# A change to a kernel

A Trainium2 kernel in Tile for eight cores. Each change is traced through the code before it is run; then its result is given, and at the end why.

## The inputs

From the reference program:

~~~python
kernel_name = 'mk_xattn_seq_d1_seqx_r2_b31990'
~~~

The reference program's inputs, by name, type and shape, before any split over the cores:

~~~text
x: bfloat16 [4, 2048, 512]
ctx_768: bfloat16 [4, 77, 384]
L0_xattn_W_text: bfloat16 [512, 512]
L0_xattn_b_text: bfloat16 [512]
L0_xattn_W_audio: bfloat16 [384, 512]
L0_xattn_b_audio: bfloat16 [512]
L0_xattn_W_out: bfloat16 [512, 512]
L0_xattn_b_out: bfloat16 [512]
L0_xattn_g1: bfloat16 [512]
L0_xattn_beta1: bfloat16 [512]
L0_xattn_g2: bfloat16 [512]
L0_xattn_beta2: bfloat16 [512]
L0_xattn_g_out: bfloat16 [512]
L0_xattn_beta_out: bfloat16 [512]
~~~

## The kernel

This version passes the check below.

~~~python
import numpy as np
from concourse import mybir
from concourse.libnrt import get_dma_mask_from_physical, PhysicalAddress
from concourse.replica_groups import logical_to_physical_core_id
ET = mybir.EngineType
ALU = mybir.AluOpType
ACTF = mybir.ActivationFunctionType
AX = mybir.AxisListType
BF = mybir.dt.bfloat16
F32 = mybir.dt.float32
XP = [(0, 1), (1, 1), (2, 2), (4, 2), (6, 2)]
NT = 8
S = 77
EPS = 1e-5
SCALE = float(1.0 / np.sqrt(np.float32(512)))
GROUPS = [(1, 2, 3), (4, 5, 6, 7)]
ORDER = """
warm_mm_512:P warm_mm_512:P warm_mm_256:P warm_mm_256:P ctxT_mm:P warm_mm_512:P ctxT_ev:D vba_mm:P xT_mm_0:P aT_0:P
warm_mm_128:P xT_ev_0:D aT_1:P warm_mm_128:P vba_ev:D aT_2:P warm_mm_256:P warm_mm_256:P vvT:D vr_mm:P mu:P
t_mm01_0:P vr_ev:D d:D b2:P t_mm23_0:P gg:D dsq:A b3:D xT_mm_1:P m0:G tT_ev_0:D q:P var:P xT_ev_1:A b4:G rk1:A
sq_0:D t_mm01_1:P rk2:A mc:D sa_0:P vs_mm:P t_mm23_1:P m:G va_0:D vs_ev:D r1a_0:A vw_mm_0:P gbb:D tT_ev_1:A sc_0:P
c:P b5:P u_0:D r1b_0:A cr:D vw_mm_1:P sq_1:A b6:D xT_mm_2:P vw_mm_2:P s2_0:D sc_1:P mx_0:D xT_ev_2:D vw_mm_3:P
ex_0:A va_1:D xT_mm_3:P vw_ev:D dg_0:A eT_mm_0:P t_mm01_2:P r1a_1:A eq_0:A eT_ev_0:D r1b_1:A res_0:P xT_ev_3:A
s2_1:D h_mm_0:P t_mm23_2:P mx_1:D bn_0:D ex_1:A xT_mm_4:P tT_ev_2:A eT_mm_1:P ag_0:D t_mm01_3:P dg_1:D y1_0:D
r2a_0:A t_mm23_3:P r2b_0:A sq_2:A eT_ev_1:D ya_0:D res_1:P xT_ev_4:A sc_2:P y2_0:D tT_ev_3:A h_mm_1:P eq_1:D va_2:D
xT_mm_5:P bn_1:D r1a_2:A t_mm01_4:P r1b_2:A sq_3:A xT_mm_6:P s2_2:D t_mm23_4:P ag_1:D mx_2:D r2a_1:A y1_1:D ex_2:A
sc_3:P r2b_1:A xT_ev_5:A eT_mm_2:P dg_2:D ya_1:D res_2:P eT_ev_2:A va_3:D eq_2:A y2_1:D tT_ev_4:A h_mm_2:P xT_mm_7:P
r1a_3:A bn_2:D t_mm01_5:P r1b_3:A sq_4:A s2_3:D t_mm23_5:P ag_2:D mx_3:D r2a_2:A y1_2:D sc_4:P ex_3:A r2b_2:A
xT_ev_6:A eT_mm_3:P dg_3:D ya_2:D res_3:P eT_ev_3:A va_4:D tT_ev_5:A y2_2:D h_mm_3:P t_mm01_6:P eq_3:A r1a_4:A
bn_3:D r1b_4:A t_mm23_6:P sq_5:A s2_4:D ag_3:D mx_4:D r2a_3:A sc_5:P y1_3:D ex_4:A r2b_3:A tT_ev_6:A eT_mm_4:P
dg_4:D ya_3:D res_4:P eT_ev_4:A va_5:D xT_ev_7:A y2_3:D h_mm_4:P eq_4:D r1a_5:A bn_4:D t_mm01_7:P r1b_5:A sq_6:A
t_mm23_7:P s2_5:D ag_4:D mx_5:D r2a_4:A y1_4:D sc_6:P ex_5:A r2b_4:A dg_5:A eT_mm_5:P va_6:D ya_4:D eq_5:A r1a_6:A
res_5:P eT_ev_5:D y2_4:D r1b_6:A h_mm_5:P tT_ev_7:A s2_6:D bn_5:D sq_7:A ag_5:D mx_6:D sc_7:P r2a_5:A y1_5:D ex_6:A
r2b_5:A dg_6:A va_7:D eT_mm_6:P ya_5:D r1a_7:A eT_ev_6:D res_6:P eq_6:A y2_5:D r1b_7:A h_mm_6:P s2_7:D bn_6:D ag_6:D
mx_7:D r2a_6:A y1_6:D ex_7:A r2b_6:A dg_7:A eT_mm_7:P ya_6:D eT_ev_7:A res_7:P y2_6:D h_mm_7:P eq_7:D bn_7:D ag_7:D
y1_7:D r2a_7:A r2b_7:A ya_7:D y2_7:D
""".split()
def input_shard_spec():
    return {
        "x": (("core_a", "core_b"), "hbm", None),
        "ctx_768": (("core_a", "core_b"), None, None),
    }
def kernel(tc, ins, outs):
    nc = tc.nc
    out = outs[0]
    xv = ins["x"][:, :, :].rearrange("a (p j) d -> p (a j) d", p=128)
    ov = out[:, :, :].rearrange("b (h p j) d -> p (b h) j d", h=2, p=128)
    def vec(name):
        return ins["L0_xattn_" + name]
    with (
        tc.sbuf_pool(name="const", bufs=1) as cp,
        tc.sbuf_pool(name="work", bufs=NT) as wp,
        tc.psum_pool(name="ps_x", bufs=2) as ps_x,
        tc.psum_pool(name="ps_t", bufs=2) as ps_t,
        tc.psum_pool(name="ps_s", bufs=2) as ps_s,
        tc.psum_pool(name="ps_h", bufs=2) as ps_h,
        tc.manual_schedule(engines={ET.PE, ET.Activation, ET.DVE, ET.Pool, ET.SP}),
    ):
        ident = cp.tile([128, 128], BF, name="ident")
        nc.vector.memset(ident[:], 1.0)
        nc.gpsimd.affine_select(ident[:], ident[:], pattern=[[-1, 128]], base=0, channel_multiplier=1, compare_op=ALU.is_equal, fill=0.0)
        warm = cp.tile([128, 512], BF, name="warm")
        nc.vector.memset(warm[:], 0.0)
        inv = cp.tile([128, 128], BF, name="inv")
        nc.vector.memset(inv[:], 1.0 / 512)
        ones = cp.tile([128, 128], BF, name="ones")
        nc.vector.memset(ones[:], 1.0)
        epst = cp.tile([128, 1], F32, name="epst")
        nc.vector.memset(epst[:], EPS)
        m = cp.tile([128, 4, 80], BF, name="m")
        nc.vector.memset(m[:, :, 77:78], 1.0 / 512)
        nc.vector.memset(m[:, :, 78:79], -1.0 / 512)
        bmx = cp.tile([128, S], BF, name="bmx")
        ctx = cp.tile([S, 384], BF, name="ctx")
        wa = [cp.tile([128, 512], BF, name=f"wa{c}") for c in range(3)]
        wt = [cp.tile([128, 2, 512], BF, name=f"wt{c}") for c in range(2)]
        wo = cp.tile([128, 4, 512], BF, name="wo")
        vba = cp.tile([4, 128], BF, name="vba")
        vr = cp.tile([12, 128], BF, name="vr")
        vs = cp.tile([4, 128], BF, name="vs")
        bo = cp.tile([S, 512], BF, name="bo")
        gob = cp.tile([128, 2, 512], BF, name="gob")
        xp = [cp.tile([128, n, 512], BF, name=f"x{i}") for i, (_, n) in enumerate(XP)]
        def load_x(i):
            j, n = XP[i]
            nc.sync.dma_start(out=xp[i][:], in_=xv[:, j : j + n, :])
        def rows(name):
            return vec(name)[:].rearrange("(c p) -> c p", c=4)
        nc.sync.dma_start(out=ctx[:], in_=ins["ctx_768"][0, :, :])
        load_x(0)
        for c in range(3):
            nc.sync.dma_start(out=wa[c][:], in_=vec("W_audio")[c * 128 : (c + 1) * 128, :])
        for c in range(2):
            nc.sync.dma_start(out=wt[c][:], in_=vec("W_text")[c * 256 : (c + 1) * 256, :].rearrange("(c p) h -> p c h", p=128))
        load_x(1)
        nc.sync.dma_start(out=wo[:], in_=vec("W_out")[:, :].rearrange("(c p) h -> p c h", p=128))
        load_x(2)
        nc.sync.dma_start(out=bo[:], in_=vec("b_out")[None, :].broadcast_to([S, 512]))
        for i, n in enumerate(("g_out", "beta_out")):
            nc.sync.dma_start(out=gob[:, i, :], in_=vec(n)[None, :].broadcast_to([128, 512]))
        for i in range(3, len(XP)):
            load_x(i)
        nc.gpsimd.dma_start(out=vba[:], in_=rows("b_audio"))
        for t, i, n in ((vr, 0, "g1"), (vr, 1, "g2"), (vr, 2, "b_text"), (vs, 0, "beta1")):
            nc.gpsimd.dma_start(out=t[4 * i : 4 * i + 4, :], in_=rows(n))
        nc.scalar.preload_act_table_set("natural_log_exp_and_others")
        def W(c, lo=0, hi=512):
            return wt[c // 2][:, c % 2, lo:hi]
        x_of = {j + q: xp[i][:, q, :] for i, (j, n) in enumerate(XP) for q in range(n)}
        mine = [cp.tile([128, 512], BF, name=f"mine{j}") for j in range(NT)]
        recv = [cp.tile([128, 7, 512], BF, name=f"recv{j}") for j in range(NT)]
        T = [dict() for _ in range(NT)]
        def work(j, name, shape, dt):
            T[j][name] = wp.tile(shape, dt, name=name)
            return T[j][name][:]
        def ps(pool, name, dt=F32):
            return pool.tile([128, 512 if dt == F32 else 1024], dt, name=name)
        def eng(e):
            return {"D": nc.vector, "G": nc.gpsimd}[e]
        def copy(e, dst, src):
            (nc.scalar.copy if e == "A" else nc.vector.tensor_copy)(dst, src)
        def mm(dst, lhsT, rhs, first=False, last=False):
            nc.tensor.matmul(dst, lhsT, rhs, start=first, stop=last, skip_group_check=True)
        def ln(dst, var, bias):
            nc.scalar.activation(dst, var, ACTF.Ln, bias=bias)
        def exph(dst, src):
            nc.scalar.activation(dst, src, ACTF.Exp, scale=-0.5)
        def blk(t, n=128):
            return t[:].rearrange("p (k s) -> p k s", k=4)[:, :, :n]
        ctxT = cp.tile([128, 3, S], BF, name="ctxT")
        baT = cp.tile([128, 4], BF, name="baT")
        vvT = cp.tile([128, 4, S], BF, name="vvT")
        d = cp.tile([128, 4, S], BF, name="d")
        dsq = cp.tile([128, 4, S], BF, name="dsq")
        m0 = cp.tile([128, 4, S], BF, name="m0")
        mc = cp.tile([128, 4, S], BF, name="mc")
        vT = cp.tile([128, 4, 4], BF, name="vT")
        gg = cp.tile([128, 4], F32, name="gg")
        ggm = cp.tile([128, 4], BF, name="ggm")
        bg = cp.tile([128, 4], BF, name="bg")
        bgf = cp.tile([128, 4], F32, name="bgf")
        rk = cp.tile([128, S], F32, name="rk")
        cr = cp.tile([128, S], F32, name="cr")
        vw = cp.tile([S, 512], BF, name="vw")
        bm = cp.tile([128, 1], F32, name="bm")
        bc = cp.tile([128, 4], F32, name="bc")
        bsq = cp.tile([128, 4], BF, name="bsq")
        bcn = cp.tile([128, 4], BF, name="bcn")
        epsb = cp.tile([128, 1], F32, name="epsb")
        P = {}
        def col(v, k):
            return v[:, k : k + 1].broadcast_to([128, 128])
        def wide(v, n=S):
            return v.unsqueeze(2).broadcast_to([128, 4, n])
        def rep(v):
            return v.unsqueeze(1).broadcast_to([128, 4, S])
        def ctxT_mm(e):
            P["ctx"] = ps(ps_x, "xT_ps", BF)
            for c in range(3):
                nc.tensor.transpose(P["ctx"][:, c * 128 : c * 128 + S], ctx[:, c * 128 : (c + 1) * 128], ident[:S, :S])
        def ctxT_ev(e):
            copy(e, ctxT[:], P["ctx"][:, :384].rearrange("p (c s) -> p c s", c=3)[:, :, :S])
        def aT(c, e):
            if c == 0:
                P["a"] = ps(ps_t, "t_ps")
            for k in range(4):
                mm(P["a"][:, k * 128 : k * 128 + S], wa[c][:, k * 128 : (k + 1) * 128], ctxT[:, c, :], c == 0 and k == 0, c == 2 and k == 3)
        def vba_mm(e):
            P["ba"] = ps(ps_x, "xT_ps", BF)
            nc.tensor.transpose(P["ba"][:, :4], vba[:], ident[:4, :4])
        def vba_ev(e):
            copy(e, baT[:], P["ba"][:, :4])
        def vvT_(e):
            nc.vector.tensor_tensor(vvT[:], blk(P["a"], S), wide(baT[:]), ALU.add)
        def mu(e):
            P["mq"] = ps(ps_s, "small")
            for k in range(4):
                mm(P["mq"][:, :S], inv[:], vvT[:, k, :], k == 0, k == 3)
        def d_(e):
            nc.vector.tensor_tensor(d[:], vvT[:], rep(P["mq"][:, :S]), ALU.subtract)
        def cols(name, src, k, n):
            def mm_(e):
                P[name] = ps(ps_x, "xT_ps", BF)
                nc.tensor.transpose(P[name][:, : 4 * n], src[:], ident[: 4 * n, : 4 * n])
            def ev_(e):
                copy(e, vT[:, k : k + n].rearrange("p a b -> p (a b)"), P[name][:, : 4 * n])
            return mm_, ev_
        vr_mm, vr_ev = cols("vr", vr, 0, 3)
        vs_mm, vs_ev = cols("vs", vs, 3, 1)
        def gg_(e):
            nc.vector.scalar_tensor_tensor(gg[:], vT[:, 0], SCALE, vT[:, 1], ALU.mult, ALU.mult)
            nc.vector.tensor_scalar(ggm[:], gg[:], 1.0 / 512, None, ALU.mult)
        def gbb(e):
            if e == "G":
                nc.gpsimd.tensor_tensor(bgf[:], vT[:, 3], vT[:, 1], ALU.mult)
                nc.gpsimd.tensor_scalar(bg[:], bgf[:], SCALE, None, ALU.mult)
            else:
                nc.vector.scalar_tensor_tensor(bg[:], vT[:, 3], SCALE, vT[:, 1], ALU.mult, ALU.mult)
        def dsq_(e):
            nc.scalar.activation(dsq[:], d[:], ACTF.Square)
        def q(e):
            for k in range(4):
                mm(P["mq"][:, 128 : 128 + S], col(ggm, k), d[:, k, :], False, k == 3)
        def m0_(e):
            eng(e).tensor_tensor(m0[:], d[:], wide(gg[:]), ALU.mult)
        def var(e):
            P["kv"] = ps(ps_h, "h_ps")
            for k in range(4):
                mm(P["kv"][:, :S], inv[:], dsq[:, k, :], k == 0, k == 3)
        def rk1(e):
            ln(rk[:], P["kv"][:, :S], epst[:])
        def rk2(e):
            exph(rk[:], rk[:])
        def mc_(e):
            nc.vector.tensor_tensor(mc[:], m0[:], rep(P["mq"][:, 128 : 128 + S]), ALU.subtract)
        def c(e):
            for k in range(4):
                mm(P["kv"][:, 128 : 128 + S], col(bg, k), d[:, k, :], False, k == 3)
        def cr_(e):
            nc.vector.tensor_tensor(cr[:], P["kv"][:, 128 : 128 + S], rk[:], ALU.mult)
        def m_(e):
            eng(e).tensor_tensor(m[:, :, :S], mc[:], rep(rk[:]), ALU.mult)
        def vw_mm(k, e):
            if k == 0:
                P["vw"] = ps(ps_h, "h_ps")
            mm(P["vw"][:S], vvT[:, k, :], wo[:, k, :], k == 0, k == 3)
        def vw_ev(e):
            nc.vector.tensor_tensor(vw[:], P["vw"][:S], bo[:], ALU.add)
        def b2(e):
            P["b"] = ps(ps_t, "t_ps")
            mm(P["b"][:, :4], inv[:], vT[:, 2], True)
        def b3(e):
            nc.vector.tensor_reduce(bm[:], P["b"][:, :4], AX.X, ALU.add)
        def b4(e):
            nc.gpsimd.tensor_scalar(bc[:], vT[:, 2], bm[:], None, ALU.subtract)
            nc.gpsimd.tensor_scalar(m[:, :, 79], bc[:], 2.0 / 512, None, ALU.mult)
            nc.gpsimd.tensor_tensor(bsq[:], bc[:], bc[:], ALU.mult)
            nc.gpsimd.tensor_scalar(bcn[:], bc[:], 1.0 / 128, None, ALU.mult)
        def b5(e):
            mm(P["b"][:, 4:8], inv[:], bsq[:])
            for k in range(4):
                mm(P["b"][:, 128 : 128 + S], col(bcn, k), m[:, k, :S], False, k == 3)
        def b6(e):
            nc.vector.tensor_reduce(epsb[:], P["b"][:, 4:8], AX.X, ALU.add)
            nc.vector.tensor_copy(bmx[:], P["b"][:, 128 : 128 + S])
            nc.vector.tensor_scalar(epsb[:], epsb[:], EPS, None, ALU.add)
        def xT_mm(j, e):
            T[j]["xT_ps"] = ps(ps_x, "xT_ps", BF)
            for c in range(4):
                nc.tensor.transpose(T[j]["xT_ps"][:, c * 128 : (c + 1) * 128], x_of[j][:, c * 128 : (c + 1) * 128], ident[:])
        def xT_ev(j, e):
            copy(e, work(j, "xT", [128, 512], BF), T[j]["xT_ps"][:, :512])
        def t_mm(j, c):
            for k in range(4):
                mm(blk(T[j]["t"])[:, k], W(c, k * 128, (k + 1) * 128), blk(T[j]["xT"])[:, c], c == 0 and k == 0, c == 3 and k == 3)
        def t_mm01(j, e):
            T[j]["t"] = ps(ps_t, "t_ps")
            t_mm(j, 0)
            t_mm(j, 1)
        def t_mm23(j, e):
            t_mm(j, 2)
            t_mm(j, 3)
        def tT_ev(j, e):
            t = work(j, "tT", [128, 512], BF)
            if j == 0:
                nc.vector.tensor_tensor(t.rearrange("p (k s) -> p k s", k=4), blk(T[j]["t"]), wide(vT[:, 2], 128), ALU.add)
            else:
                copy(e, t, T[j]["t"][:])
        def sq(j, e):
            t = work(j, "sq", [128, 512], BF)
            if e == "A":
                nc.scalar.activation(t, T[j]["tT"][:], ACTF.Square)
            else:
                nc.vector.tensor_tensor(t, T[j]["tT"][:], T[j]["tT"][:], ALU.mult)
        def sq_sum(j, last):
            for k in range(4):
                mm(T[j]["sm"][:, 79:80], blk(T[j]["sq"])[:, k], inv[:, :1], False, last and k == 3)
        def sa(j, e):
            T[j]["sm"] = ps(ps_s, "small")
            for k in range(4):
                mm(T[j]["sm"][:, 77:79], blk(T[j]["tT"])[:, k], m[:, k, 77:79], k == 0)
            sq_sum(j, False)
        def sc(j, e):
            if j == 0:
                for k in range(4):
                    mm(T[j]["sm"][:, :S], blk(T[j]["tT"])[:, k], mc[:, k, :S], False, k == 3)
            else:
                T[j]["sm"] = ps(ps_s, "small")
                mm(T[j]["sm"][:, :S], ones[:], bmx[:], True)
                for k in range(4):
                    mm(T[j]["sm"][:, :80], blk(T[j]["tT"])[:, k], m[:, k, :])
                sq_sum(j, True)
        def va(j, e):
            sm = T[j]["sm"]
            nc.vector.tensor_scalar(work(j, "r", [128, 1], F32), sm[:, 77:78], sm[:, 78:79], sm[:, 79:80], ALU.mult, ALU.add)
        def r1a(j, e):
            ln(T[j]["r"][:], T[j]["r"][:], epsb[:] if j else epst[:])
        def r1b(j, e):
            exph(T[j]["r"][:], T[j]["r"][:])
        def u(j, e):
            nc.vector.tensor_tensor(work(j, "u", [128, S], F32), T[j]["sm"][:, :S], rk[:], ALU.mult)
        def s2(j, e):
            src = T[j]["sm"][:, :S] if j else T[j]["u"][:]
            nc.vector.scalar_tensor_tensor(work(j, "s2", [128, S], F32), src, T[j]["r"][:], cr[:], ALU.mult, ALU.add)
        def mx(j, e):
            nc.vector.tensor_reduce(work(j, "nmax", [128, 1], F32), T[j]["s2"][:], AX.X, ALU.max, negate=True)
        def ex(j, e):
            nc.scalar.activation(work(j, "e", [128, S], BF), T[j]["s2"][:], ACTF.Exp, bias=T[j]["nmax"][:], accum_out=work(j, "esum", [128, 1], F32))
        def eT_mm(j, e):
            T[j]["eT_ps"] = T[j]["sm"][:S, 256:320].bitcast(BF)
            nc.tensor.transpose(T[j]["eT_ps"], T[j]["e"][:], ident[:])
        def eT_ev(j, e):
            copy(e, work(j, "eT", [S, 128], BF), T[j]["eT_ps"])
        def dg(j, e):
            t = work(j, "dg", [128, 128], BF)
            if e == "A":
                nc.scalar.activation(t, ident[:], ACTF.Copy, scale=T[j]["esum"][:])
            else:
                nc.vector.tensor_scalar(t, ident[:], T[j]["esum"][:], None, ALU.mult)
        def eq(j, e):
            t = work(j, "eq", [128, 1], F32)
            if e == "A":
                nc.scalar.activation(t, T[j]["esum"][:], ACTF.Square, scale=float(EPS**0.5))
            else:
                nc.vector.scalar_tensor_tensor(t, T[j]["esum"][:], T[j]["esum"][:], epst[:], ALU.mult, ALU.mult)
        def res(j, e):
            T[j]["h"] = ps(ps_h, "h_ps")
            mm(T[j]["h"][:], T[j]["dg"][:], x_of[j], True)
        def h_mm(j, e):
            mm(T[j]["h"][:], T[j]["eT"][:], vw[:], False, True)
        def bn(j, e):
            nc.vector.bn_stats(work(j, "bst", [128, 6], F32), T[j]["h"][:])
        def ag(j, e):
            nc.vector.bn_aggr(work(j, "bmv", [128, 2], F32), T[j]["bst"][:])
        def r2a(j, e):
            ln(work(j, "ro", [128, 1], F32), T[j]["bmv"][:, 1:2], T[j]["eq"][:])
        def r2b(j, e):
            exph(T[j]["ro"][:], T[j]["ro"][:])
        def y1(j, e):
            nc.vector.scalar_tensor_tensor(work(j, "z", [128, 512], BF), T[j]["h"][:], T[j]["bmv"][:, 0:1], gob[:, 0, :], ALU.subtract, ALU.mult)
        def ya(j, e):
            t = work(j, "ya", [128, 512], BF)
            if e == "A":
                nc.scalar.activation(t, T[j]["z"][:], ACTF.Copy, scale=T[j]["ro"][:])
            else:
                nc.vector.tensor_scalar(t, T[j]["z"][:], T[j]["ro"][:], None, ALU.mult)
        def y2(j, e):
            eng(e).tensor_tensor(mine[j][:], T[j]["ya"][:], gob[:, 1, :], ALU.add)
        def nm(j, e):
            nc.vector.scalar_tensor_tensor(work(j, "nm", [128, 1], F32), T[j]["bmv"][:, 0:1], -1.0, T[j]["ro"][:], ALU.mult, ALU.mult)
        def z(j, e):
            nc.scalar.activation(work(j, "z", [128, 512], BF), T[j]["h"][:], ACTF.Identity, bias=T[j]["nm"][:], scale=T[j]["ro"][:])
        def zg(j, e):
            eng(e).tensor_tensor(work(j, "zg", [128, 512], BF), T[j]["z"][:], gob[:, 0, :], ALU.mult)
        def o(j, e):
            eng(e).tensor_tensor(mine[j][:], T[j]["zg"][:], gob[:, 1, :], ALU.add)
        P["warm"] = ps(ps_h, "h_ps")
        def warm_mm(n, e):
            mm(P["warm"][:, :n], warm[:, :128], warm[:, :n], True, True)
        steps = dict(locals())
        late = []
        for s in ORDER:
            name, e = s.split(":")
            name, _, j = name.rpartition("_") if name.rpartition("_")[2].isdigit() else (name, "", "")
            f = steps[name + "_"] if name + "_" in steps else steps[name]
            if e == "G" and name in ("y2", "o"):
                late.append((f, int(j), e))
            elif j:
                f(int(j), e)
            else:
                f(e)
        with tc.collective(
            replica_groups=[list(range(8))], shared_outs=[t[:] for t in recv], sems=len(GROUPS) * NT
        ) as cc:
            for arm in tc.SwitchCoreId([ET.Pool, ET.SP], n=256):
                me = arm.logical % 8
                mask = {}
                for r in range(1, 8):
                    src = PhysicalAddress.from_phys(logical_to_physical_core_id(arm.logical - me + r, arm.node_id_4))
                    dst = PhysicalAddress.from_phys(logical_to_physical_core_id(arm.logical - me, arm.node_id_4))
                    mask[r] = get_dma_mask_from_physical(src.phys, dst.phys)
                if me == 0:
                    cc.wait_entry_barrier(synchronizes=[])
                    for j in range(NT):
                        for i, g in enumerate(GROUPS):
                            cc.wait_inc(cc.sems[j * len(GROUPS) + i], sum(mask[r].bit_count() for r in g), acquire=[recv[j][:, g[0] - 1 : g[-1], :]])
                for j in range(NT):
                    for f, jj, e in late:
                        if jj == j:
                            f(j, e)
                    if me == 0:
                        nc.sync.dma_start(out=ov[:, 0, j, :], in_=mine[j][:])
                        for g in GROUPS:
                            nc.sync.dma_start(out=ov[:, g[0] : g[-1] + 1, j, :], in_=recv[j][:, g[0] - 1 : g[-1], :])
                    else:
                        i = [me in g for g in GROUPS].index(True)
                        cc.remote_dma(
                            recv[j][:, me - 1, :],
                            mine[j][:],
                            remote_sem=cc.sems[j * len(GROUPS) + i],
                            pid=dst.pnc,
                            routing_id=dst.rid,
                            dma_engine_mask=mask[me],
                        )
~~~

## The check

Each version is built for the chip and then run in the instruction-level simulator with its race detector on. The run must end, and the outputs must be finite and agree with the reference within bounds. A version can fail by a data race, a semaphore race, a deadlock, NaN or inf, wrong values, a read of memory that it has not written, or a refusal by the build. The simulator fills memory that was never written with NaN and refuses most reads of bytes that still belong to an earlier tile. Tile gives a tile its slot at its first write; tiles of one tag take their slots in the order in which the code first writes them, while other ready work may be reordered; a deadlock over slots is found when the kernel is built. The race detector takes semaphore waits and drains, with what follows from them, as order. Queue order serves between TensorE's matmuls and transposes, except in the row-tile case below; on another engine it does not order a compute instruction's write after an earlier compute instruction's read, whatever the distance. It also counts as data races, when nothing orders them, two engines on one PSUM bank and 32-partition quadrant, reads included; two matmuls from different row tiles of one tiling mode into one bank and quadrant; and two Pool instructions in which different Q7 cores both read or both write the same 16 partitions, the cores being counted from each operand's start partition. A wait on an engine's compute instruction covers its earlier compute instructions. Most reads of SBUF or PSUM bytes last written under another tensor's name are refused, padding included.

## Change 1, to the kernel above

~~~diff
--- before.py
+++ after.py
@@ -10,6 +10,7 @@
 F32 = mybir.dt.float32
 XP = [(0, 1), (1, 1), (2, 2), (4, 2), (6, 2)]
 NT = 8
+PARTS = [(0, 0, 256), (0, 256, 256)] + [(j, 0, 512) for j in range(1, NT)]
 S = 77
 EPS = 1e-5
 SCALE = float(1.0 / np.sqrt(np.float32(512)))
@@ -18,22 +19,21 @@
 warm_mm_512:P warm_mm_512:P warm_mm_256:P warm_mm_256:P ctxT_mm:P warm_mm_512:P ctxT_ev:D vba_mm:P xT_mm_0:P aT_0:P
 warm_mm_128:P xT_ev_0:D aT_1:P warm_mm_128:P vba_ev:D aT_2:P warm_mm_256:P warm_mm_256:P vvT:D vr_mm:P mu:P
 t_mm01_0:P vr_ev:D d:D b2:P t_mm23_0:P gg:D dsq:A b3:D xT_mm_1:P m0:G tT_ev_0:D q:P var:P xT_ev_1:A b4:G rk1:A
-sq_0:D t_mm01_1:P rk2:A mc:D sa_0:P vs_mm:P t_mm23_1:P m:G va_0:D vs_ev:D r1a_0:A vw_mm_0:P gbb:D tT_ev_1:A sc_0:P
-c:P b5:P u_0:D r1b_0:A cr:D vw_mm_1:P sq_1:A b6:D xT_mm_2:P vw_mm_2:P s2_0:D sc_1:P mx_0:D xT_ev_2:D vw_mm_3:P
-ex_0:A va_1:D xT_mm_3:P vw_ev:D dg_0:A eT_mm_0:P t_mm01_2:P r1a_1:A eq_0:A eT_ev_0:D r1b_1:A res_0:P xT_ev_3:A
-s2_1:D h_mm_0:P t_mm23_2:P mx_1:D bn_0:D ex_1:A xT_mm_4:P tT_ev_2:A eT_mm_1:P ag_0:D t_mm01_3:P dg_1:D y1_0:D
-r2a_0:A t_mm23_3:P r2b_0:A sq_2:A eT_ev_1:D ya_0:D res_1:P xT_ev_4:A sc_2:P y2_0:D tT_ev_3:A h_mm_1:P eq_1:D va_2:D
-xT_mm_5:P bn_1:D r1a_2:A t_mm01_4:P r1b_2:A sq_3:A xT_mm_6:P s2_2:D t_mm23_4:P ag_1:D mx_2:D r2a_1:A y1_1:D ex_2:A
-sc_3:P r2b_1:A xT_ev_5:A eT_mm_2:P dg_2:D ya_1:D res_2:P eT_ev_2:A va_3:D eq_2:A y2_1:D tT_ev_4:A h_mm_2:P xT_mm_7:P
-r1a_3:A bn_2:D t_mm01_5:P r1b_3:A sq_4:A s2_3:D t_mm23_5:P ag_2:D mx_3:D r2a_2:A y1_2:D sc_4:P ex_3:A r2b_2:A
-xT_ev_6:A eT_mm_3:P dg_3:D ya_2:D res_3:P eT_ev_3:A va_4:D tT_ev_5:A y2_2:D h_mm_3:P t_mm01_6:P eq_3:A r1a_4:A
-bn_3:D r1b_4:A t_mm23_6:P sq_5:A s2_4:D ag_3:D mx_4:D r2a_3:A sc_5:P y1_3:D ex_4:A r2b_3:A tT_ev_6:A eT_mm_4:P
-dg_4:D ya_3:D res_4:P eT_ev_4:A va_5:D xT_ev_7:A y2_3:D h_mm_4:P eq_4:D r1a_5:A bn_4:D t_mm01_7:P r1b_5:A sq_6:A
-t_mm23_7:P s2_5:D ag_4:D mx_5:D r2a_4:A y1_4:D sc_6:P ex_5:A r2b_4:A dg_5:A eT_mm_5:P va_6:D ya_4:D eq_5:A r1a_6:A
-res_5:P eT_ev_5:D y2_4:D r1b_6:A h_mm_5:P tT_ev_7:A s2_6:D bn_5:D sq_7:A ag_5:D mx_6:D sc_7:P r2a_5:A y1_5:D ex_6:A
-r2b_5:A dg_6:A va_7:D eT_mm_6:P ya_5:D r1a_7:A eT_ev_6:D res_6:P eq_6:A y2_5:D r1b_7:A h_mm_6:P s2_7:D bn_6:D ag_6:D
-mx_7:D r2a_6:A y1_6:D ex_7:A r2b_6:A dg_7:A eT_mm_7:P ya_6:D eT_ev_7:A res_7:P y2_6:D h_mm_7:P eq_7:D bn_7:D ag_7:D
-y1_7:D r2a_7:A r2b_7:A ya_7:D y2_7:D
+sq_0:D t_mm01_1:P rk2:A mc:D sa_0:P vs_mm:P t_mm23_1:P m:G va_0:D vs_ev:D r1_0:G vw_mm_0:P gbb:D tT_ev_1:A sc_0:P
+c:P b5:P u_0:D cr:D vw_mm_1:P sq_1:A b6:D xT_mm_2:P vw_mm_2:P s2_0:D sc_1:P mx_0:D xT_ev_2:D vw_mm_3:P ex_0:A va_1:D
+xT_mm_3:P vw_ev:D dg_0:A eT_mm_0:P t_mm01_2:P r1_1:G eq_0:G eT_ev_0:D res_0:P xT_ev_3:A s2_1:D h_mm_0:P t_mm23_2:P
+mx_1:D bn_0:D ex_1:A xT_mm_4:P tT_ev_2:A eT_mm_1:P ag_0:D t_mm01_3:P dg_1:D y1h0_0:D y1h1_0:D r2_0:G t_mm23_3:P
+sq_2:A eT_ev_1:D yah0_0:D yah1_0:D res_1:P xT_ev_4:A sc_2:P y2h0_0:D y2h1_0:D snd_0:G snd_1:G tT_ev_3:A h_mm_1:P
+eq_1:G va_2:D xT_mm_5:P bn_1:D r1_2:G t_mm01_4:P sq_3:A xT_mm_6:P s2_2:D t_mm23_4:P ag_1:D mx_2:D r2_1:G y1_1:D
+ex_2:A sc_3:P xT_ev_5:A eT_mm_2:P dg_2:D ya_1:D res_2:P eT_ev_2:A va_3:D eq_2:G y2_1:D snd_2:G tT_ev_4:A h_mm_2:P
+xT_mm_7:P r1_3:G bn_2:D t_mm01_5:P sq_4:A s2_3:D t_mm23_5:P ag_2:D mx_3:D r2_2:G y1_2:D sc_4:P ex_3:A xT_ev_6:A
+eT_mm_3:P dg_3:D ya_2:D res_3:P eT_ev_3:A va_4:D tT_ev_5:A y2_2:D snd_3:G h_mm_3:P t_mm01_6:P eq_3:G r1_4:G bn_3:D
+t_mm23_6:P sq_5:A s2_4:D ag_3:D mx_4:D r2_3:G sc_5:P y1_3:D ex_4:A tT_ev_6:A eT_mm_4:P dg_4:D ya_3:D res_4:P
+eT_ev_4:A va_5:D xT_ev_7:A y2_3:D snd_4:G h_mm_4:P eq_4:G r1_5:G bn_4:D t_mm01_7:P sq_6:A t_mm23_7:P s2_5:D ag_4:D
+mx_5:D r2_4:G y1_4:D sc_6:P ex_5:A dg_5:A eT_mm_5:P va_6:D ya_4:D eq_5:G r1_6:G res_5:P eT_ev_5:D y2_4:D snd_5:G
+h_mm_5:P tT_ev_7:A s2_6:D bn_5:D sq_7:A ag_5:D mx_6:D sc_7:P r2_5:G y1_5:D ex_6:A dg_6:A va_7:D eT_mm_6:P ya_5:D
+r1_7:G eT_ev_6:D res_6:P eq_6:G y2_5:D snd_6:G h_mm_6:P s2_7:D bn_6:D ag_6:D mx_7:D r2_6:G y1_6:D ex_7:A dg_7:A
+eT_mm_7:P ya_6:D eT_ev_7:A res_7:P y2_6:D snd_7:G h_mm_7:P eq_7:G bn_7:D ag_7:D y1_7:D r2_7:G ya_7:D y2_7:D snd_8:G
 """.split()
 def input_shard_spec():
     return {
@@ -67,6 +67,8 @@
         nc.vector.memset(ones[:], 1.0)
         epst = cp.tile([128, 1], F32, name="epst")
         nc.vector.memset(epst[:], EPS)
+        mhalf = cp.tile([128, 1], F32, name="mhalf")
+        nc.vector.memset(mhalf[:], -0.5)
         m = cp.tile([128, 4, 80], BF, name="m")
         nc.vector.memset(m[:, :, 77:78], 1.0 / 512)
         nc.vector.memset(m[:, :, 78:79], -1.0 / 512)
@@ -107,8 +109,8 @@
         def W(c, lo=0, hi=512):
             return wt[c // 2][:, c % 2, lo:hi]
         x_of = {j + q: xp[i][:, q, :] for i, (j, n) in enumerate(XP) for q in range(n)}
-        mine = [cp.tile([128, 512], BF, name=f"mine{j}") for j in range(NT)]
-        recv = [cp.tile([128, 7, 512], BF, name=f"recv{j}") for j in range(NT)]
+        mine = [cp.tile([128, n], BF, name=f"mine{i}") for i, (_, _, n) in enumerate(PARTS)]
+        recv = [cp.tile([128, 7, n], BF, name=f"recv{i}") for i, (_, _, n) in enumerate(PARTS)]
         T = [dict() for _ in range(NT)]
         def work(j, name, shape, dt):
             T[j][name] = wp.tile(shape, dt, name=name)
@@ -293,15 +295,15 @@
         def va(j, e):
             sm = T[j]["sm"]
             nc.vector.tensor_scalar(work(j, "r", [128, 1], F32), sm[:, 77:78], sm[:, 78:79], sm[:, 79:80], ALU.mult, ALU.add)
-        def r1a(j, e):
-            ln(T[j]["r"][:], T[j]["r"][:], epsb[:] if j else epst[:])
-        def r1b(j, e):
-            exph(T[j]["r"][:], T[j]["r"][:])
+        def r1(j, e):
+            t = work(j, "rv", [128, 1], F32)
+            nc.gpsimd.tensor_scalar(t, T[j]["r"][:], epsb[:] if j else EPS, None, ALU.add)
+            nc.gpsimd.tensor_tensor(t, t, mhalf[:], ALU.pow)
         def u(j, e):
             nc.vector.tensor_tensor(work(j, "u", [128, S], F32), T[j]["sm"][:, :S], rk[:], ALU.mult)
         def s2(j, e):
             src = T[j]["sm"][:, :S] if j else T[j]["u"][:]
-            nc.vector.scalar_tensor_tensor(work(j, "s2", [128, S], F32), src, T[j]["r"][:], cr[:], ALU.mult, ALU.add)
+            nc.vector.scalar_tensor_tensor(work(j, "s2", [128, S], F32), src, T[j]["rv"][:], cr[:], ALU.mult, ALU.add)
         def mx(j, e):
             nc.vector.tensor_reduce(work(j, "nmax", [128, 1], F32), T[j]["s2"][:], AX.X, ALU.max, negate=True)
         def ex(j, e):
@@ -322,7 +324,7 @@
             if e == "A":
                 nc.scalar.activation(t, T[j]["esum"][:], ACTF.Square, scale=float(EPS**0.5))
             else:
-                nc.vector.scalar_tensor_tensor(t, T[j]["esum"][:], T[j]["esum"][:], epst[:], ALU.mult, ALU.mult)
+                eng(e).tensor_scalar(t, T[j]["esum"][:], T[j]["esum"][:], EPS, ALU.mult, ALU.mult)
         def res(j, e):
             T[j]["h"] = ps(ps_h, "h_ps")
             mm(T[j]["h"][:], T[j]["dg"][:], x_of[j], True)
@@ -332,46 +334,31 @@
             nc.vector.bn_stats(work(j, "bst", [128, 6], F32), T[j]["h"][:])
         def ag(j, e):
             nc.vector.bn_aggr(work(j, "bmv", [128, 2], F32), T[j]["bst"][:])
-        def r2a(j, e):
-            ln(work(j, "ro", [128, 1], F32), T[j]["bmv"][:, 1:2], T[j]["eq"][:])
-        def r2b(j, e):
-            exph(T[j]["ro"][:], T[j]["ro"][:])
-        def y1(j, e):
-            nc.vector.scalar_tensor_tensor(work(j, "z", [128, 512], BF), T[j]["h"][:], T[j]["bmv"][:, 0:1], gob[:, 0, :], ALU.subtract, ALU.mult)
-        def ya(j, e):
-            t = work(j, "ya", [128, 512], BF)
+        def r2(j, e):
+            t = work(j, "ro", [128, 1], F32)
+            nc.gpsimd.tensor_tensor(t, T[j]["bmv"][:, 1:2], T[j]["eq"][:], ALU.add)
+            nc.gpsimd.tensor_tensor(t, t, mhalf[:], ALU.pow)
+        def cols_of(t, h):
+            return t[:] if h is None else t[:, 256 * h : 256 * h + 256]
+        def y1(j, e, h=None):
+            if not h:
+                work(j, "z", [128, 512], BF)
+            nc.vector.scalar_tensor_tensor(cols_of(T[j]["z"], h), cols_of(T[j]["h"], h), T[j]["bmv"][:, 0:1], cols_of(gob[:, 0], h), ALU.subtract, ALU.mult)
+        def ya(j, e, h=None):
+            if not h:
+                work(j, "ya", [128, 512], BF)
+            dst, src = cols_of(T[j]["ya"], h), cols_of(T[j]["z"], h)
             if e == "A":
-                nc.scalar.activation(t, T[j]["z"][:], ACTF.Copy, scale=T[j]["ro"][:])
-            else:
-                nc.vector.tensor_scalar(t, T[j]["z"][:], T[j]["ro"][:], None, ALU.mult)
-        def y2(j, e):
-            eng(e).tensor_tensor(mine[j][:], T[j]["ya"][:], gob[:, 1, :], ALU.add)
-        def nm(j, e):
-            nc.vector.scalar_tensor_tensor(work(j, "nm", [128, 1], F32), T[j]["bmv"][:, 0:1], -1.0, T[j]["ro"][:], ALU.mult, ALU.mult)
-        def z(j, e):
-            nc.scalar.activation(work(j, "z", [128, 512], BF), T[j]["h"][:], ACTF.Identity, bias=T[j]["nm"][:], scale=T[j]["ro"][:])
-        def zg(j, e):
-            eng(e).tensor_tensor(work(j, "zg", [128, 512], BF), T[j]["z"][:], gob[:, 0, :], ALU.mult)
-        def o(j, e):
-            eng(e).tensor_tensor(mine[j][:], T[j]["zg"][:], gob[:, 1, :], ALU.add)
-        P["warm"] = ps(ps_h, "h_ps")
-        def warm_mm(n, e):
-            mm(P["warm"][:, :n], warm[:, :128], warm[:, :n], True, True)
-        steps = dict(locals())
-        late = []
-        for s in ORDER:
-            name, e = s.split(":")
-            name, _, j = name.rpartition("_") if name.rpartition("_")[2].isdigit() else (name, "", "")
-            f = steps[name + "_"] if name + "_" in steps else steps[name]
-            if e == "G" and name in ("y2", "o"):
-                late.append((f, int(j), e))
-            elif j:
-                f(int(j), e)
-            else:
-                f(e)
-        with tc.collective(
-            replica_groups=[list(range(8))], shared_outs=[t[:] for t in recv], sems=len(GROUPS) * NT
-        ) as cc:
+                nc.scalar.activation(dst, src, ACTF.Copy, scale=T[j]["ro"][:])
+            else:
+                nc.vector.tensor_scalar(dst, src, T[j]["ro"][:], None, ALU.mult)
+        def y2(j, e, h=None):
+            eng(e).tensor_tensor(mine[j + 1 if h is None else h][:], cols_of(T[j]["ya"], h), cols_of(gob[:, 1], h), ALU.add)
+        def half(f, h):
+            return lambda j, e: f(j, e, h)
+        y1h0, y1h1, yah0, yah1, y2h0, y2h1 = (half(f, h) for f in (y1, ya, y2) for h in range(2))
+        def snd(i, e):
+            j, c0, n = PARTS[i]
             for arm in tc.SwitchCoreId([ET.Pool, ET.SP], n=256):
                 me = arm.logical % 8
                 mask = {}
@@ -379,26 +366,32 @@
                     src = PhysicalAddress.from_phys(logical_to_physical_core_id(arm.logical - me + r, arm.node_id_4))
                     dst = PhysicalAddress.from_phys(logical_to_physical_core_id(arm.logical - me, arm.node_id_4))
                     mask[r] = get_dma_mask_from_physical(src.phys, dst.phys)
+                sems = cc.sems[i * len(GROUPS) :]
                 if me == 0:
-                    cc.wait_entry_barrier(synchronizes=[])
-                    for j in range(NT):
-                        for i, g in enumerate(GROUPS):
-                            cc.wait_inc(cc.sems[j * len(GROUPS) + i], sum(mask[r].bit_count() for r in g), acquire=[recv[j][:, g[0] - 1 : g[-1], :]])
-                for j in range(NT):
-                    for f, jj, e in late:
-                        if jj == j:
-                            f(j, e)
-                    if me == 0:
-                        nc.sync.dma_start(out=ov[:, 0, j, :], in_=mine[j][:])
-                        for g in GROUPS:
-                            nc.sync.dma_start(out=ov[:, g[0] : g[-1] + 1, j, :], in_=recv[j][:, g[0] - 1 : g[-1], :])
-                    else:
-                        i = [me in g for g in GROUPS].index(True)
-                        cc.remote_dma(
-                            recv[j][:, me - 1, :],
-                            mine[j][:],
-                            remote_sem=cc.sems[j * len(GROUPS) + i],
-                            pid=dst.pnc,
-                            routing_id=dst.rid,
-                            dma_engine_mask=mask[me],
-                        )
+                    if i == 0:
+                        cc.wait_entry_barrier(synchronizes=[])
+                    for g, sem in zip(GROUPS, sems):
+                        cc.wait_inc(sem, sum(mask[r].bit_count() for r in g), acquire=[recv[i][:, g[0] - 1 : g[-1], :]])
+                    nc.sync.dma_start(out=ov[:, 0, j, c0 : c0 + n], in_=mine[i][:])
+                    for g in GROUPS:
+                        nc.sync.dma_start(out=ov[:, g[0] : g[-1] + 1, j, c0 : c0 + n], in_=recv[i][:, g[0] - 1 : g[-1], :])
+                else:
+                    k = [me in g for g in GROUPS].index(True)
+                    cc.remote_dma(
+                        recv[i][:, me - 1, :], mine[i][:], remote_sem=sems[k], pid=dst.pnc, routing_id=dst.rid, dma_engine_mask=mask[me]
+                    )
+        P["warm"] = ps(ps_h, "h_ps")
+        def warm_mm(n, e):
+            mm(P["warm"][:, :n], warm[:, :128], warm[:, :n], True, True)
+        with tc.collective(
+            replica_groups=[list(range(8))], shared_outs=[t[:] for t in recv], sems=len(GROUPS) * len(PARTS)
+        ) as cc:
+            steps = dict(locals())
+            for s in ORDER:
+                name, e = s.split(":")
+                name, _, j = name.rpartition("_") if name.rpartition("_")[2].isdigit() else (name, "", "")
+                f = steps[name + "_"] if name + "_" in steps else steps[name]
+                if j:
+                    f(int(j), e)
+                else:
+                    f(e)
~~~

### Trace

1. The diff in order.
 - `PARTS`: nine entries, two 256-column halves of j=0, then j=1..7 whole.
 - `ORDER`: `r1a/r1b`, `r2a/r2b` become `r1`, `r2` on Pool; every `eq` goes to Pool; j=0 gets `y1h0/1`, `yah0/1`, `y2h0/1`; `snd_0..8` appear.
 - `mhalf`: new [128,1] F32 constant, -0.5.
 - `mine`, `recv`: now nine tiles each, sized by `PARTS`.
 - `r1`: new tag `rv`; `s2` reads `rv`. `eq`: `tensor_scalar` with EPS immediate.
 - `r2`: Pool add then pow into `ro`. `y1/ya/y2`: optional half. `nm, z, zg, o`, late list removed.
 - `snd`: switch, waits, output DMAs and remote DMAs per part, inside a collective that now encloses all steps. Semaphores: len(GROUPS)·9 = 18, formerly 16.

2. Does name lookup reach the right functions? `y1h0_0` splits into `y1h0` and 0; `snd_8` into `snd` and 8; `b2` has no digit suffix and calls `f(e)`. `steps = dict(locals())` is now taken after `half`, `snd` and `warm_mm` exist. The generator yields (y1,0),(y1,1),(ya,0),(ya,1),(y2,0),(y2,1), matching the left side. `snd` reads `cc` as a closure, bound by `as cc` before the first step runs. `half` binds f and h through parameters, so no late binding. Lookup holds.

3. Indices. `y2` writes `mine[j + 1 if h is None else h]`: halves go to mine[0] and mine[1] ([128,256]); j=1 to mine[2]; j=7 to mine[8]. `snd(0)` has (0,0,256), `snd(1)` (0,256,256), `snd(4)` (3,0,512), `snd(8)` (7,0,512). Each matches its tile. Output slices `ov[:, g[0] : g[-1] + 1, j, c0 : c0 + n]` for g=(1,2,3) are [128,3,n], against `recv[i][:, 0:3, :]`, also [128,3,n]; for (4..7), [128,4,n] against planes 3:7. The two j=0 parts cover columns 0:256 and 256:512, so DRAM writes are disjoint and complete.

4. First writes of halves. `if not h` allocates z and ya for None and 0; h=1 reuses them. `y1h0_0` precedes `y1h1_0`, both precede `yah0_0`, `yah1_0`, then the two `y2h`. All 512 columns of z and ya are written under the same names before being read. `cols_of(gob[:, 0], h)` gives [128,256]. The h PSUM tile is 512 F32, one bank; both halves read it on DVE after `h_mm_0`. Splitting reads adds no second engine to that bank. Its slot is released after the second half, and no ps_h tile's first write moves before an older user's last read in code order.

5. Order of Pool producers and consumers.
 - j=0: `va_0`, `r1_0`, then `u_0`, `s2_0`. `r1_0` uses the EPS immediate, so `epsb`, written later by `b6`, is not needed.
 - j=1: `b6:D` and `va_1` precede `r1_1:G`, and `s2_1` follows.
 - j=4: `va_4`, `r1_4`, `s2_4`. j=7: `va_7`, `r1_7`, `s2_7`.
 - `r2_0` follows `eq_0` and `ag_0`; `r2_4` follows `eq_4`, `ag_4`; `r2_7` follows `eq_7`, `ag_7`; each `ya` follows its `r2`.
 No read precedes its writer. The work tags are used at most eight times with bufs=8, so `rv` and `ro` never reuse a slot.

6. Are the new Pool operands legal? The Trainium skill's PSUM page says GpSimd cannot touch PSUM at all. `T[j]["r"]` is an SBUF copy made by DVE's `va`; `bmv`, `eq`, `esum`, `epsb`, `mhalf` are SBUF work or const tiles. None is PSUM. `mhalf` is memset near the start. Whether Pool's tensor_tensor has `ALU.pow` is a point on which the Trainium skill does not say; the printed code gives no type or shape reason for a refusal: F32, [128,1] throughout.

7. Could consecutive Pool instructions race? In `r1` the second instruction reads t just written. The skill's GPSIMD page says Pool cores are not held together between instructions, but core k owns partitions 16k..16k+15; every operand here starts at partition 0 with 128 rows, so each core reads its own bytes. The read after write is a tracked tile dependency, and Tile generates the semaphore. The in-place pow reads and writes the same element.

8. Values. exp(-0.5·ln(v+eps)) equals (v+eps)^-0.5. For `r2`: base is var + esum²·EPS, positive since esum includes exp(0)=1. For `r1`: sm77·sm78+sm79 is E[t²]-mean², plus EPS or epsb ≥ EPS. Formerly ln needed the same positive base, so no new NaN domain. `eq` computes esum·esum·EPS, same as before. `y2` for halves uses matching beta columns.

9. Semaphores. `sems = cc.sems[i * 2 :]`; the zip takes two. i=0 uses 0,1; i=4 uses 8,9; i=8 uses 16,17: 18 in all. Sender me=2 takes k=0, me=6 takes k=1, in its own part's slice. Each semaphore receives one group's increments and is waited on once for the sum of mask bit counts, so no later part can fill an earlier count.

10. Removed waits: formerly core 0 waited for the entry barrier and all counts before any output DMA. Now the barrier is at i==0, first in program order, and each part waits for its own two groups, with `acquire` on exactly the recv planes that its DMAs then read. mine[i] is written by `y2` before `snd` in every case: `y2h1_0` before `snd_0`, `y2_3` before `snd_4`, `y2_7` before `snd_8`. mine and recv tiles are never rewritten, so in-flight sends meet no overwrite.

11. Can core 0 stall for ever? Pool or SP may sit in `snd_0` while `r1_2` waits behind it. What it awaits is cores 1..7 reaching their own `snd_0`, which depends on their local compute and on collective entry, now before all compute. No printed line makes senders wait on core 0's later Pool work. On SP every input load is issued before the first `snd`; on Pool all `rows` DMAs are too. The delay costs time without forming a cycle. The internals of the collective and of `SwitchCoreId` are not printed.

12. Space: mine stays 8 KiB and recv 56 KiB per partition (2·3.5+7·7); `mhalf` and `rv` add little.

13. Weighing: no fault follows from the printed lines. The riskiest new access is core 0's read of recv[i] in the middle of the program, closed by the per-part `cc.wait_inc(... acquire=[recv[i]...])`. Residual risk lies in Pool's pow and in nine switches inside one open collective. The forecast is that the version passes.

Verdict before the run: it passes the check (chance of passing: 72 in 100).

### Result

The version passed the check.

## Why change 1 passed

A near version was refused by the build:

~~~text
AssertionError: tensor_scalar on nc.gpsimd: op0=add and op1=pow must each be one of bypass, add, subtract, mult, max, min, is_equal, is_gt, is_ge, is_le, is_lt, the Pool engine's TENSOR_SCALAR op set (neuron-cc: NCC_IXCG966 "Instruction engine check failed (Pool)"; a bit-vector op pair is a Vector-engine-only form there, NCC_IBIR766). not_equal and the bit-vector ops run on nc.vector.tensor_scalar; divide, pow, mod and abs_max on neither engine's tensor_scalar
~~~

From that version to this one:

~~~diff
--- before.py
+++ after.py
@@ -68,4 +68,6 @@
         epst = cp.tile([128, 1], F32, name="epst")
         nc.vector.memset(epst[:], EPS)
+        mhalf = cp.tile([128, 1], F32, name="mhalf")
+        nc.vector.memset(mhalf[:], -0.5)
         m = cp.tile([128, 4, 80], BF, name="m")
         nc.vector.memset(m[:, :, 77:78], 1.0 / 512)
@@ -296,5 +298,6 @@
         def r1(j, e):
             t = work(j, "rv", [128, 1], F32)
-            nc.gpsimd.tensor_scalar(t, T[j]["r"][:], epsb[:] if j else EPS, -0.5, ALU.add, ALU.pow)
+            nc.gpsimd.tensor_scalar(t, T[j]["r"][:], epsb[:] if j else EPS, None, ALU.add)
+            nc.gpsimd.tensor_tensor(t, t, mhalf[:], ALU.pow)
         def u(j, e):
             nc.vector.tensor_tensor(work(j, "u", [128, S], F32), T[j]["sm"][:, :S], rk[:], ALU.mult)
@@ -333,5 +336,7 @@
             nc.vector.bn_aggr(work(j, "bmv", [128, 2], F32), T[j]["bst"][:])
         def r2(j, e):
-            nc.gpsimd.tensor_scalar(work(j, "ro", [128, 1], F32), T[j]["bmv"][:, 1:2], T[j]["eq"][:], -0.5, ALU.add, ALU.pow)
+            t = work(j, "ro", [128, 1], F32)
+            nc.gpsimd.tensor_tensor(t, T[j]["bmv"][:, 1:2], T[j]["eq"][:], ALU.add)
+            nc.gpsimd.tensor_tensor(t, t, mhalf[:], ALU.pow)
         def cols_of(t, h):
             return t[:] if h is None else t[:, 256 * h : 256 * h + 256]
~~~

The place where it could most easily have broken is the inverse square root moved to Pool. The near version wrote it as one instruction in both `r1` and `r2`: `-0.5, ALU.add, ALU.pow` on `nc.gpsimd.tensor_scalar`. The build refused that pair, "op0=add and op1=pow". The message does not name the function; `r1_0` is likely, since it comes first in `ORDER`.

The rule comes from the message: Pool's TENSOR_SCALAR takes bypass, add, subtract, mult, max, min and the listed comparisons, and pow on neither engine's `tensor_scalar`.

This version keeps the add (`tensor_scalar(..., None, ALU.add)` in `r1`, `tensor_tensor(..., ALU.add)` in `r2`) and raises with `nc.gpsimd.tensor_tensor(t, t, mhalf[:], ALU.pow)`. `mhalf` is a [128,1] F32 SBUF tile filled by `nc.vector.memset(mhalf[:], -0.5)` before use, because `tensor_tensor` needs the exponent as a tensor. The run accepted that form.

Moving the exchange among the compute steps holds too. Here `cc.wait_inc` only declares a count, and core 0's later accesses to `recv[i]`, here its output DMAs, wait for it. Pool's later `r1` and `r2` are not held by it.

On a chip. No chip run of this version is shown, and a pass in the simulator leaves that open.

The trace in hindsight. The forecast was right. Step 6 stood nearest to the real risk, but left pow open: its legality rested on "a point on which the Trainium skill does not say". It asked about `tensor_tensor`, the form that decides, but did not say that `tensor_scalar` would refuse pow. The run settles that doubt.

Step 10 is false: "formerly core 0 waited for the entry barrier and all counts before any output DMA". `cc.wait_inc` executes nothing here, and its counts gated accesses to the acquired `recv` planes; the first output DMA, from `mine[0]`, waited for none of them.

Step 11 is false where "Pool or SP may sit in `snd_0` while `r1_2` waits behind it" takes the counts to hold Pool: `wait_inc` as called here holds no engine itself. The result settles its doubt about a stall.

Step 8 is false for j≥1 where "sm77·sm78+sm79 is E[t²]-mean²": `sc` multiplies by all 80 columns of `m`, and `b4` fills column 79 with `bc` times 2/512, so column 79 of `sm` also holds twice the mean of t·bc. That term can be negative; with the mean of bc² inside `epsb` the sum is the variance with the bias included, plus EPS, so the base is still positive in exact arithmetic.

Steps 2, 3, 5, 9 and 12 recount correctly: 18 semaphores, 8 KiB and 56 KiB.

To carry over. When arithmetic moves to Pool, check each op against the set allowed for that exact instruction form: here pow was refused in `tensor_scalar` and accepted in `tensor_tensor` with a tensor exponent. When a collective's waits move among compute steps, check whether each wait holds an engine or only later accesses to the acquired buffers.
